# The front stage "fin": semaphores of the double-buffered skip loads, with the surrounding norm, routing and scatter pipeline

A Trainium2 kernel in raw Bass, reviewed for correctness before it was run.

## The reference

~~~python
import numpy as np
import jax
import jax.numpy as jnp
def _softmax(x, axis=-1):
    return jax.nn.softmax(x, axis=axis)
def _gelu(x):
    return jax.nn.gelu(x, approximate=True)
def _silu(x):
    return jax.nn.silu(x)
def _sigmoid(x):
    return jax.nn.sigmoid(x)
def _layernorm(x, axis=-1, eps=1e-05):
    m = jnp.mean(x, axis=axis, keepdims=True)
    v = jnp.var(x, axis=axis, keepdims=True)
    return (x - m) / jnp.sqrt(v + eps)
def _scatter_add(tgt, idx, src, axis=0):
    return tgt.at[idx].add(src)
def _segment_sum(src, seg, n):
    return jax.ops.segment_sum(src, seg, n)
kernel_name = 'mk_gps_d1_gnn_r8_c9d666'
def setup_inputs(seed: int=0):
    np.random.seed(seed)
    _w = jnp.asarray
    def _rec_inputs():
        import jax
        import jax.numpy as jnp
        _gk = jax.random.key(seed)
        x = -0.0003713 + 1 * jax.random.normal(jax.random.fold_in(_gk, 1), (6250, 256), jnp.float32)
        _s = jax.random.randint(jax.random.fold_in(_gk, 2), (50000,), 0, 6250, jnp.int32)
        _d = jax.random.randint(jax.random.fold_in(_gk, 3), (50000,), 0, 6250, jnp.int32)
        _loop = jnp.arange(6250, dtype=jnp.int32)
        src = jnp.concatenate([_s, _d, _loop])
        dst = jnp.concatenate([_d, _s, _loop])
        _o = jnp.argsort(dst, stable=True)
        src = src[_o]
        dst = dst[_o]
        edge_attr_194 = 0.000189139 + 1.00015 * jax.random.normal(jax.random.fold_in(_gk, 11), (106250, 194), jnp.float32)
        return (x, src, dst, edge_attr_194)
    x, src, dst, edge_attr_194 = _rec_inputs()
    def _L0_gnn_setup():
        import jax, jax.numpy as jnp
        import numpy as np
        N = 6250
        E = 31250
        IN = 256
        OUT = 256
        H = 4
        C = OUT // H
        MSG = 128
        TIME = 64
        ED = MSG + TIME + 2
        def _glorot(k, shape):
            return (jax.random.normal(k, shape, jnp.float32) / np.sqrt(shape[0])).astype(jnp.float32)
        def _tconv(x, src, dst, edge_attr, Wq, bq, Wk, bk, Wv, bv, We, Ws, bs):
            n = x.shape[0]
            q = (x @ Wq + bq).reshape(n, H, C)
            k = (x @ Wk + bk).reshape(n, H, C)
            v = (x @ Wv + bv).reshape(n, H, C)
            e = (edge_attr @ We).reshape(-1, H, C)
            kj = k[src] + e
            vj = v[src] + e
            logits = jnp.einsum('ehc,ehc->eh', q[dst], kj) / np.sqrt(C)
            m = jax.lax.stop_gradient(jax.ops.segment_max(logits, dst, num_segments=n))
            ex = jnp.exp(logits - m[dst])
            denom = jax.ops.segment_sum(ex, dst, num_segments=n)
            a = ex / (denom[dst] + 1e-16)
            agg = jax.ops.segment_sum(vj * a[:, :, None], dst, num_segments=n)
            return agg.reshape(n, H * C) + x @ Ws + bs
        ks = jax.random.split(jax.random.key(seed), 16)
        z = lambda: jnp.zeros((H * C,), jnp.float32)
        inp = {'x': jax.random.normal(ks[0], (N, IN), jnp.float32), 'edge_index': jax.random.randint(ks[1], (2, E), 0, N), 'edge_attr': jax.random.normal(ks[2], (E, ED), jnp.float32), 'Wq1': _glorot(ks[3], (IN, H * C)), 'bq1': z(), 'Wk1': _glorot(ks[4], (IN, H * C)), 'bk1': z(), 'Wv1': _glorot(ks[5], (IN, H * C)), 'bv1': z(), 'We1': _glorot(ks[6], (ED, H * C)), 'Ws1': _glorot(ks[7], (IN, H * C)), 'bs1': z(), 'Wq2': _glorot(ks[8], (OUT, H * C)), 'bq2': z(), 'Wk2': _glorot(ks[9], (OUT, H * C)), 'bk2': z(), 'Wv2': _glorot(ks[10], (OUT, H * C)), 'bv2': z(), 'We2': _glorot(ks[11], (ED, H * C)), 'Ws2': _glorot(ks[12], (OUT, H * C)), 'bs2': z()}
        return inp
    _L0_gnn_all = _L0_gnn_setup()
    _L0_gnn_in = {k: v for k, v in _L0_gnn_all.items() if k in ('Wq1', 'bq1', 'Wk1', 'bk1', 'Wv1', 'bv1', 'We1', 'Ws1', 'bs1', 'Wq2', 'bq2', 'Wk2', 'bk2', 'Wv2', 'bv2', 'We2', 'Ws2', 'bs2')}
    del _L0_gnn_all
    def _L0_mix_setup():
        import jax, jax.numpy as jnp
        import numpy as np
        HEADS = 4
        DIM_HEAD = 32
        key = jax.random.key(seed)
        k1, k2, k3 = jax.random.split(key, 3)
        B, L, D = (16, 1024, 256)
        hidden = HEADS * DIM_HEAD
        x = jax.random.normal(k1, (B, L, D), dtype=jnp.float32)
        W_qkv = jax.random.normal(k2, (D, 3 * hidden), dtype=jnp.float32) * D ** (-0.5)
        W_out = jax.random.normal(k3, (hidden, D), dtype=jnp.float32) * hidden ** (-0.5)
        b_out = jnp.zeros((D,), dtype=jnp.float32)
        return {'x': x, 'W_qkv': W_qkv, 'W_out': W_out, 'b_out': b_out}
    _L0_mix_all = _L0_mix_setup()
    _L0_mix_in = {k: v for k, v in _L0_mix_all.items() if k in ('W_qkv', 'W_out', 'b_out')}
    del _L0_mix_all
    def _L0_ffn_setup():
        import jax, jax.numpy as jnp
        import numpy as np
        E = 8
        K = 2
        D = 256
        H = 512
        DOUT = 256
        EPS = 1e-05
        key = jax.random.key(seed)
        ks = jax.random.split(key, 9)
        s = 0.02
        return {'x': jax.random.normal(ks[0], (4, 1024, D), jnp.float32), 'gamma': 1.0 + 0.05 * jax.random.normal(ks[1], (D,), jnp.float32), 'beta': 0.05 * jax.random.normal(ks[2], (D,), jnp.float32), 'Wr': 0.01 * jax.random.normal(ks[3], (D, E), jnp.float32), 'br': jnp.zeros((E,), jnp.float32), 'W1': s * jax.random.normal(ks[4], (E, D, H), jnp.float32), 'b1': s * jax.random.normal(ks[5], (E, H), jnp.float32), 'W2': s * jax.random.normal(ks[6], (E, H, DOUT), jnp.float32), 'b2': s * jax.random.normal(ks[7], (E, DOUT), jnp.float32)}
    _L0_ffn_all = _L0_ffn_setup()
    _L0_ffn_in = {k: v for k, v in _L0_ffn_all.items() if k in ('gamma', 'beta', 'Wr', 'br', 'W1', 'b1', 'W2', 'b2')}
    del _L0_ffn_all
    return {'x': x, 'src': src, 'dst': dst, 'edge_attr_194': edge_attr_194, 'L0_gnn_Wq1': _L0_gnn_in['Wq1'], 'L0_gnn_bq1': _L0_gnn_in['bq1'], 'L0_gnn_Wk1': _L0_gnn_in['Wk1'], 'L0_gnn_bk1': _L0_gnn_in['bk1'], 'L0_gnn_Wv1': _L0_gnn_in['Wv1'], 'L0_gnn_bv1': _L0_gnn_in['bv1'], 'L0_gnn_We1': _L0_gnn_in['We1'], 'L0_gnn_Ws1': _L0_gnn_in['Ws1'], 'L0_gnn_bs1': _L0_gnn_in['bs1'], 'L0_gnn_Wq2': _L0_gnn_in['Wq2'], 'L0_gnn_bq2': _L0_gnn_in['bq2'], 'L0_gnn_Wk2': _L0_gnn_in['Wk2'], 'L0_gnn_bk2': _L0_gnn_in['bk2'], 'L0_gnn_Wv2': _L0_gnn_in['Wv2'], 'L0_gnn_bv2': _L0_gnn_in['bv2'], 'L0_gnn_We2': _L0_gnn_in['We2'], 'L0_gnn_Ws2': _L0_gnn_in['Ws2'], 'L0_gnn_bs2': _L0_gnn_in['bs2'], 'L0_mix_W_qkv': _L0_mix_in['W_qkv'], 'L0_mix_W_out': _L0_mix_in['W_out'], 'L0_mix_b_out': _L0_mix_in['b_out'], 'L0_ffn_gamma': _L0_ffn_in['gamma'], 'L0_ffn_beta': _L0_ffn_in['beta'], 'L0_ffn_Wr': _L0_ffn_in['Wr'], 'L0_ffn_br': _L0_ffn_in['br'], 'L0_ffn_W1': _L0_ffn_in['W1'], 'L0_ffn_b1': _L0_ffn_in['b1'], 'L0_ffn_W2': _L0_ffn_in['W2'], 'L0_ffn_b2': _L0_ffn_in['b2']}
def reference(x, src, dst, edge_attr_194, L0_gnn_Wq1, L0_gnn_bq1, L0_gnn_Wk1, L0_gnn_bk1, L0_gnn_Wv1, L0_gnn_bv1, L0_gnn_We1, L0_gnn_Ws1, L0_gnn_bs1, L0_gnn_Wq2, L0_gnn_bq2, L0_gnn_Wk2, L0_gnn_bk2, L0_gnn_Wv2, L0_gnn_bv2, L0_gnn_We2, L0_gnn_Ws2, L0_gnn_bs2, L0_mix_W_qkv, L0_mix_W_out, L0_mix_b_out, L0_ffn_gamma, L0_ffn_beta, L0_ffn_Wr, L0_ffn_br, L0_ffn_W1, L0_ffn_b1, L0_ffn_W2, L0_ffn_b2):
    import jax
    import jax.numpy as jnp
    def _L0_gnn_ref(x, edge_index, edge_attr, Wq1, bq1, Wk1, bk1, Wv1, bv1, We1, Ws1, bs1, Wq2, bq2, Wk2, bk2, Wv2, bv2, We2, Ws2, bs2):
        import jax, jax.numpy as jnp
        import numpy as np
        N = 6250
        E = 31250
        IN = 256
        OUT = 256
        H = 4
        C = OUT // H
        MSG = 128
        TIME = 64
        ED = MSG + TIME + 2
        def _glorot(k, shape):
            return (jax.random.normal(k, shape, jnp.float32) / np.sqrt(shape[0])).astype(jnp.float32)
        def _tconv(x, src, dst, edge_attr, Wq, bq, Wk, bk, Wv, bv, We, Ws, bs):
            n = x.shape[0]
            q = (x @ Wq + bq).reshape(n, H, C)
            k = (x @ Wk + bk).reshape(n, H, C)
            v = (x @ Wv + bv).reshape(n, H, C)
            e = (edge_attr @ We).reshape(-1, H, C)
            kj = k[src] + e
            vj = v[src] + e
            logits = jnp.einsum('ehc,ehc->eh', q[dst], kj) / np.sqrt(C)
            m = jax.lax.stop_gradient(jax.ops.segment_max(logits, dst, num_segments=n))
            ex = jnp.exp(logits - m[dst])
            denom = jax.ops.segment_sum(ex, dst, num_segments=n)
            a = ex / (denom[dst] + 1e-16)
            agg = jax.ops.segment_sum(vj * a[:, :, None], dst, num_segments=n)
            return agg.reshape(n, H * C) + x @ Ws + bs
        src, dst = (edge_index[0], edge_index[1])
        h = jax.nn.relu(_tconv(x, src, dst, edge_attr, Wq1, bq1, Wk1, bk1, Wv1, bv1, We1, Ws1, bs1))
        return _tconv(h, src, dst, edge_attr, Wq2, bq2, Wk2, bk2, Wv2, bv2, We2, Ws2, bs2)
    def _L0_mix_ref(x, W_qkv, W_out, b_out):
        import jax, jax.numpy as jnp
        import numpy as np
        HEADS = 4
        DIM_HEAD = 32
        B, L, D = x.shape
        scale = DIM_HEAD ** (-0.5)
        qkv = jnp.einsum('bld,df->blf', x, W_qkv)
        qkv = qkv.reshape(B, L, 3, HEADS, DIM_HEAD)
        q = jnp.transpose(qkv[:, :, 0], (0, 2, 1, 3)) * scale
        k = jax.nn.softmax(jnp.transpose(qkv[:, :, 1], (0, 2, 1, 3)), axis=2)
        v = jnp.transpose(qkv[:, :, 2], (0, 2, 1, 3))
        context = jnp.einsum('bhld,bhle->bhde', k, v)
        out = jnp.einsum('bhde,bhld->bhle', context, q)
        out = jnp.transpose(out, (0, 2, 1, 3)).reshape(B, L, HEADS * DIM_HEAD)
        return jnp.einsum('blf,fd->bld', out, W_out) + b_out
    def _L0_ffn_ref(x, gamma, beta, Wr, br, W1, b1, W2, b2):
        import jax, jax.numpy as jnp
        import numpy as np
        E = 8
        K = 2
        D = 256
        H = 512
        DOUT = 256
        EPS = 1e-05
        mu = jnp.mean(x, axis=-1, keepdims=True)
        var = jnp.mean(jnp.square(x - mu), axis=-1, keepdims=True)
        xn = (x - mu) * jax.lax.rsqrt(var + EPS) * gamma + beta
        logits = jnp.einsum('bsd,de->bse', xn, Wr) + br
        top_vals, top_idx = jax.lax.top_k(logits, K)
        w = jax.nn.softmax(top_vals, axis=-1)
        w_full = jnp.einsum('bsk,bske->bse', w, jax.nn.one_hot(top_idx, E, dtype=w.dtype))
        y = jnp.zeros(x.shape[:-1] + (DOUT,), x.dtype)
        for e in range(E):
            h = jax.nn.gelu(jnp.einsum('bsd,dh->bsh', xn, W1[e]) + b1[e], approximate=False)
            y_e = jnp.einsum('bsh,hd->bsd', h, W2[e]) + b2[e]
            y = y + y_e * w_full[..., e, None]
        return y
    edge_index = jnp.stack([src, dst])
    xn = _layernorm(x, axis=-1)
    x = x + _L0_gnn_ref(xn, edge_index, edge_attr_194, L0_gnn_Wq1, L0_gnn_bq1, L0_gnn_Wk1, L0_gnn_bk1, L0_gnn_Wv1, L0_gnn_bv1, L0_gnn_We1, L0_gnn_Ws1, L0_gnn_bs1, L0_gnn_Wq2, L0_gnn_bq2, L0_gnn_Wk2, L0_gnn_bk2, L0_gnn_Wv2, L0_gnn_bv2, L0_gnn_We2, L0_gnn_Ws2, L0_gnn_bs2) + _L0_mix_ref(xn[None], L0_mix_W_qkv, L0_mix_W_out, L0_mix_b_out)[0]
    x = x + _L0_ffn_ref(_layernorm(x, axis=-1)[None], L0_ffn_gamma, L0_ffn_beta, L0_ffn_Wr, L0_ffn_br, L0_ffn_W1, L0_ffn_b1, L0_ffn_W2, L0_ffn_b2)[0]
    return x
_drawn_inputs = setup_inputs
def setup_inputs(seed=0):
    import zlib
    import numpy as np
    out = dict(_drawn_inputs(seed))
    spreads = {'L0_gnn_bq1': (0.0, 0.1),
     'L0_gnn_bk1': (0.0, 0.8),
     'L0_gnn_bv1': (0.0, 0.1),
     'L0_gnn_bs1': (0.0, 0.1),
     'L0_gnn_bq2': (0.0, 0.1),
     'L0_gnn_bk2': (0.0, 0.8),
     'L0_gnn_bv2': (0.0, 0.1),
     'L0_gnn_bs2': (0.0, 0.1),
     'L0_mix_b_out': (0.0, 0.1),
     'L0_ffn_br': (0.0, 0.1)}
    factors = {'L0_ffn_gamma': 8.0, 'L0_ffn_beta': 6.961, 'L0_ffn_b1': 8.0, 'L0_ffn_b2': 6.359}
    for name, (base, spread) in spreads.items():
        noise = np.random.default_rng([zlib.crc32(name.encode()), seed]).standard_normal(out[name].shape)
        drawn = base * np.exp(spread * noise) if base else spread * noise
        out[name] = jnp.asarray(drawn.astype(out[name].dtype))
    for name, factor in factors.items():
        out[name] = (out[name] * factor).astype(out[name].dtype)
    return out
~~~

## The kernel before

This version failed with a semaphore race:

~~~text
SemaphoreRace: DVE (I-52381) waits for semaphore $113 fin_s_sk0 >= 16, which can be met by SP (I-51027) (incremented it to 16) and also by SP (I-51034) (incremented it to 32): on hardware the wait may pass after either.
~~~

Parts that the change does not touch are left out, as marked.

~~~python
from contextlib import ExitStack
import concourse.bass as bass
from concourse import mybir
P = 128
D = 256
H = 4
C = D // H
ED = 194
EK = ED // 2
EP = 112
MH = 128
MC = 32
EX = 8
HID = 512
EPS = 1e-5
FEW = 255.0
FAR = 1e30
T, HT, LAG, RV = 20, 10, 36, 40
AHEAD = 5
PEEL, LOOP = 4, 10
A = D + H
CA = C + 1
# ... lines 23 to 26 left out
ALU = mybir.AluOpType
ACT = mybir.ActivationFunctionType
AX = mybir.AxisListType.X
# ... lines 30 to 45 left out
class Stage:
# ... lines 47 to 55 left out
    def sb(self, name, shape, dt=F32):
        return self.ctx.enter_context(self.nc.sbuf_tensor(f"{self.name}_{name}", shape, dt))
    def ps(self, name, shape, dt=F32):
        return self.ctx.enter_context(self.nc.psum_tensor(f"{self.name}_{name}", shape, dt))
    def sem(self, name):
        self.sems.append(self.nc.alloc_semaphore(f"{self.name}_{name}"))
# ... lines 62 to 88 left out
def plan(nc, z, g, src_t, dst_t, dst_first):
    U, NSP, NT = z.U, z.NSP, z.NT
    with Stage(nc, "plan") as st:
# ... lines 92 to 122 left out
        NTR = 2 * U
# ... lines 124 to 242 left out
def nodes(nc, z, g, layer, a):
    UB, NB, one = z.UB, z.NB, layer == 1
    with Stage(nc, f"nodes{layer}") as st:
        W = st.sb("W", [P, 2, 4 * D])
# ... lines 247 to 270 left out
        s_tr, s_xT, s_pj, s_ev, s_evm = (st.sem(n) for n in ("s_tr", "s_xT", "s_pj", "s_ev", "s_evm"))
        s_sk, s_step = st.sem("s_sk"), st.sem("s_step")
        NW = 4 + 4 + (1 if one else 0)
        LAG = min(2, UB)
        J_STAT, J_DEV = min(1, UB - 1), min(3, UB - 1)
# ... lines 276 to 295 left out
        def _(act):
            act.wait_ge(s_eps, 1)
            def store(i, j):
                b = i * UB + j
                act.wait_ge(s_ev, b + 1)
                act.dma_start(g.kvD[bass.ds(b * P, P), :], kvs[:, j, 0:2 * D]).then_inc(s_st[j], 16)
                act.dma_start((g.baseD if one else g.skipD)[bass.ds(b * P, P), :],
                              kvs[:, j, 2 * D:3 * D]).then_inc(s_st[j], 16)
            def deviation(i):
# ... lines 305 to 384 left out
        def _(dve):
# ... lines 386 to 434 left out
            def body(i, more):
                for j in range(UB):
# ... lines 437 to 444 left out
                    else:
                        ins.then_inc(s_sk, 1)
                        dve.wait_ge(s_sk, b + 1)
                        dve.wait_ge(s_r[j], 16 * i + 16)
                        nc.vector.tensor_tensor(kvs[:, j, 2 * D:3 * D], kvs[:, j, 2 * D:3 * D], res[:, j, :], ALU.add).then_inc(s_ev, 1)
# ... lines 450 to 454 left out
def mix(nc, z, g, a):
    UB, NB, N = z.UB, z.NB, z.N
    with Stage(nc, "mix") as st:
# ... lines 458 to 473 left out
        G = st.sb("G", [P, D])
        M = st.sb("M", [P, 2, D])
# ... lines 476 to 612 left out
def edges(nc, z, g, layer, a):
    NS, NCH = z.NS, z.NS // T
    with Stage(nc, f"edge{layer}") as st:
# ... lines 616 to 629 left out
        FB = st.sb("FB", [P, 2 * P])
        TT = st.sb("TT", [P, 32])
        X = st.sb("X", [P, 32])
        Y = st.sb("Y", [P, 40])
        R = st.sb("R", [P, 1])
        GX = st.sb("GX", [P, 32])
        GY = st.sb("GY", [P, 32])
# ... lines 637 to 659 left out
        NM = 12
# ... lines 661 to 850 left out
                    dve.wait_ge(s_m, past + k)
                here = kept
                for q in range(HT):
                    j = 2 * q
                    both = slice(j % HT, j % HT + 2)
                    bank = slice(j % 4, j % 4 + 2)
                    e = ps[:, bank, 0:D]
                    if here is None and lagged(c, j):
                        here = blocks(c * T + j - LAG)
                    if q == 3 and closed(c):
                        step(2)
                        nc.vector.transpose(TT[:, :], FB[:, 112:144]).then_inc(s_m, 1)
                    if q == 8 and closed(c):
                        dve.wait_ge(s_ex, c)
                        need(dve, s_acc, (c - 1) * T)
                        at = g.acc[:, bass.ds(here[0], 1), :].rearrange("p o (h k) -> p (o h) k", h=H)
                        nc.vector.tensor_tensor(at, at, fn[:, :].unsqueeze(2).to_broadcast([P, H, CA]), ALU.mult).then_inc(s_resc, 1)
                    if lagged(c, j):
                        if q == 8:
                            dve.wait_ge(s_resc, c)
                        add(c, j, here[0])
                    if main(c):
                        for k in (j % HT, j % HT + 1):
                            dve.wait_ge(s_kv[k], 32 * c + 16 * (j // HT) + 16)
                        dve.wait_ge(s_pe, c * T + j + 2)
                        nc.vector.tensor_tensor(kj[:, q % 2, :, :], kv[:, both, 0:D], e, ALU.add).then_inc(s_kj, 1)
                    if q == 5 and closed(c):
                        step(11)
                        nc.vector.tensor_tensor(Df[:, :], MT, B2[:, :], ALU.subtract).then_inc(s_D, 1)
                        nc.vector.scalar_tensor_tensor(out=dl[:, :], in0=GX[:, 15:16], scalar=B2[:, 0:1], in1=B2[:, 0:1],
                                                       op0=ALU.min, op1=ALU.subtract).then_inc(s_m, 1)
                    if q == 3 and closed(c):
                        step(4)
                        nc.vector.tensor_tensor_scan(X[:, 1:T + 1], wp[:, o, 0, :], TT[:, 0:T], R[:, 0:1], ALU.add, ALU.max).then_inc(s_m, 1)
                        nc.vector.tensor_tensor_scan(Y[:, T - 1::-1], wp[:, o, 1, rev], TT[:, T - 1::-1], -FAR, ALU.add, ALU.max).then_inc(s_m, 1)
                    if main(c):
                        need(dve, s_w, c * T + j - (RV - 2))
                        nc.vector.tensor_tensor(vj[:, p * T + j:p * T + j + 2, :], kv[:, both, D:2 * D], e, ALU.add).then_inc(s_vj, 1)
                    if q == 5 and closed(c):
                        step(12)
                        nc.vector.tensor_scalar(Ym[:, :], mask4[:, :], dl[:, 0:1], None, ALU.mult).then_inc(s_Y, 1)
                    if q == HT - 1 and not more:
                        then = None
                    elif lagged(c, j + 2):
                        then = blocks(c * T + j + 2 - LAG)
                    else:
                        then = None
                    if q == 3 and closed(c):
                        step(6)
                        nc.vector.tensor_copy(R[:, :], X[:, T:T + 1]).then_inc(s_m, 1)
                        nc.vector.transpose(GX[:, :], X[:, 0:32]).then_inc(s_m, 1)
                        nc.vector.transpose(GY[:, :], Y[:, 1:33]).then_inc(s_m, 1)
                    if lagged(c, j + 1):
                        add(c, j + 1, here[1])
                    here = then
                    if main(c):
                        dve.wait_ge(s_kj, c * HT + q + 1)
                        nc.vector.tensor_tensor(prod[:, q % 2, :, :], kj[:, q % 2, :, :], ps[:, bank, D:2 * D], ALU.mult).then_inc(s_prod, 1)
                    if q == 4 and closed(c):
                        step(8)
                        nc.vector.tensor_tensor_scan(F2[:, :], pen[:, o, 0, :], MT, GX[:, 15:16], ALU.add, ALU.max).then_inc(s_m, 1)
                    if q == 0:
                        if isinstance(c, int) and not 0 < c <= NCH:
                            pass
                        else:
                            reduce(c - 1, o, HT - 1)
                    elif main(c):
                        reduce(c, p, q - 1)
                    if j % HT == 0 and lagged(c, j + 6):
                        onehot(2 * c - (3 if j < HT else 2), 1 if j < HT else 0)
                    if q == 4 and closed(c):
                        step(10)
                        nc.vector.tensor_tensor_scan(B2[:, rev], pen[:, o, 1, rev], F2[:, rev], GY[:, 16:17], ALU.add, ALU.max).then_inc(s_m, 1)
                    if closed(c):
                        if q == 2:
                            dve.wait_ge(s_mt, c)
                            dve.wait_ge(s_pen[o], 80 * (u if p else u - 1) + 80)
                            nc.vector.tensor_tensor_scan(FB[:, 0:P], pen[:, o, 0, :], MT, -FAR, ALU.add, ALU.max).then_inc(s_m, 1)
                            nc.vector.tensor_tensor_scan(FB[:, 2 * P - 1:P - 1:-1], pen[:, o, 1, rev], MTr, -FAR, ALU.add, ALU.max).then_inc(s_m, 1)
                            nc.vector.tensor_copy(X[:, 0:1], R[:, :]).then_inc(s_m, 1)
                return here
            chunks(dve, chunk)
            dve.wait_ge(s_acc, NS)
            dve.sem_inc(s_step, 1)
def front(nc, z, g, a):
    UB, NB, NE, CAPT, NI = z.UB, z.NB, z.NE, z.CAPT, z.NB // z.UB
    with Stage(nc, "fin") as st:
        Wr = st.sb("Wr", [P, 2, EX])
        br = st.sb("br", [P, EX])
        gam = st.sb("gam", [P, 2])
        bet = st.sb("bet", [P, 2])
        eps = st.sb("eps", [P, 1])
        zr = st.sb("zr", [P, D])
        sk = st.sb("sk", [P, 2, UB, D])
        den = st.sb("den", [P, UB, H])
        rden = st.sb("rden", [P, UB, H])
        x1 = st.sb("x1", [P, UB, D])
        stat = st.sb("stat", [P, UB, 6])
        mv = st.sb("mv", [P, 2, UB, 2])
        sd = st.sb("sd", [P, 2, UB])
        rs = st.sb("rs", [P, 2, UB])
        rs1 = st.sb("rs1", [P, 2, UB])
        nb = st.sb("nb", [P, 2, UB])
        xn = st.sb("xn", [P, 2, UB, D])
        xT = st.sb("xT", [P, 4, 2, P])
        lg = st.sb("lg", [P, UB, EX])
        top = st.sb("top", [P, UB, 8])
        idx = st.sb("idx", [P, UB, 8], U32)
        pick = st.sb("pick", [P, 2, UB])
        dif = st.sb("dif", [P, NB])
        ex = st.sb("ex", [P, NB])
        ex1 = st.sb("ex1", [P, NB])
        e8i = st.sb("e8i", [P, EX], I32)
        e8 = st.sb("e8", [P, EX])
        base = st.sb("base", [P, EX])
        tri = st.sb("tri", [P, P])
        keep0 = st.sb("keep0", [P, EX, UB + 1])
        O = st.sb("O", [P, 2, UB, EX])
        B = st.sb("B", [P, 2, EX, UB + 1])
        S = st.sb("S", [P, 2, EX, UB + 1])
        T1 = st.sb("T1", [P, UB, EX])
        tmp = st.sb("tmp", [P, 2, UB, EX])
        posf = st.sb("posf", [P, 2, UB])
        cnt = st.sb("cnt", [P, EX])
        cnti = st.sb("cnti", [P, EX], I32)
        zrow = st.sb("zrow", [P, EX], I32)
        zrf = st.sb("zrf", [P, EX])
        tl = st.sb("tl", [P, EX])
        gap = st.sb("gap", [P, EX])
        end = st.sb("end", [P, EX])
        ti = st.sb("ti", [P, NE], I32)
        tf = st.sb("tf", [P, NE])
        ge = st.sb("ge", [P, 2, NE])
        et = st.sb("et", [P, NE])
        tr = st.sb("tr", [P, NE])
        pT = st.ps("pT", [P, 2, 2 * D])
        pl = st.ps("pl", [P, 2 * D])
        pr = st.ps("pr", [P, 2, 2 * D])
        s_w, s_eps, s_c, s_x1, s_mv, s_sd, s_xn, s_tr, s_xT, s_pl, s_lg, s_r, s_step = (
            st.sem(n) for n in ("s_w", "s_eps", "s_c", "s_x1", "s_mv", "s_sd", "s_xn", "s_tr", "s_xT", "s_pl", "s_lg", "s_r", "s_step"))
        s_sk = [st.sem(f"s_sk{j}") for j in range(UB)]
        s_st = [st.sem(f"s_st{j}") for j in range(UB)]
        s_sc = [st.sem(f"s_sc{j}") for j in range(UB)]
        s_io, s_zr, s_zs, s_big, s_B, s_mm, s_T, s_pos, s_run, s_cm, s_dif, s_exp, s_pad, s_spare = (
            st.sem(n) for n in ("s_io", "s_zr", "s_zs", "s_big", "s_B", "s_mm", "s_T", "s_pos", "s_run", "s_cm", "s_dif", "s_exp",
                                "s_pad", "s_spare"))
        block = st.block()
        @block.sync
        def _(sp):
            sp.dma_start(Wr[:, :, :], a["Wr"].rearrange("(c p) n -> p c n", p=P)).then_inc(s_w, 16)
            sp.dma_start(br[:, :], a["br"].partition_broadcast(P)).then_inc(s_w, 16)
            sp.dma_start(gam[:, :], a["gamma_T"]).then_inc(s_w, 16)
            sp.dma_start(bet[:, :], a["beta_T"]).then_inc(s_w, 16)
            def skips(i):
                for j in range(UB):
                    need(sp, s_xn, (i - 2) * UB + j + 1)
                    sp.dma_start(sk[:, i % 2, j, :], g.skipD[(i * UB + j) * P:(i * UB + j + 1) * P, :]).then_inc(s_sk[j], 16)
            skips(0)
            skips(1)
            for i in range(NI):
                for j in range(UB):
                    b = i * UB + j
                    sp.wait_ge(s_x1, b + 1)
                    sp.dma_start(g.x1D[b * P:(b + 1) * P, :], x1[:, j, :]).then_inc(s_st[j], 16)
                if i == 0:
                    for e in range(EX):
                        sp.dma_start(g.W1[:, e, :, :], a["W1"][e].rearrange("(c p) n -> p c n", p=P)).then_inc(s_big, 16)
                    sp.dma_start(g.b1[:, :, :], a["b1_T"]).then_inc(s_big, 16)
                    sp.dma_start(g.b2[:, :, :].rearrange("p e n -> p (e n)"), a["b2"].rearrange("e n -> (e n)").partition_broadcast(P)).then_inc(s_big, 16)
                if i == 2:
                    for e in range(EX):
                        sp.dma_start(g.W2[:, e, :, :], a["W2"][e].rearrange("(c p) n -> p c n", p=P)).then_inc(s_big, 16)
                if i + 2 < NI:
                    skips(i + 2)
            sp.wait_ge(s_zr, 1)
            rows = g.xsD.rearrange("(t p) d -> p t d", p=P)
            for k in range(EX):
                sp.dma_start(rows[:, EX * CAPT + k, :], zr[:, :]).then_inc(s_zs, 16)
            sp.wait_ge(s_pad, 1)
            first = table(nc, sp, zrow[0:1, :], (EX * CAPT - 1) * P)
            for e in range(EX):
                sp.dma_start(g.xsD[bass.ds(first[e], P), :], zr[:, :]).then_inc(s_zs, 16)
            sp.wait_ge(s_zs, 32 * EX)
            sp.wait_ge(s_big, 16 * (2 * EX + 2))
            for j in range(UB):
                sp.wait_ge(s_st[j], 16 * NI)
        @block.scalar
        def _(act):
            act.wait_ge(s_eps, 1)
            act.wait_ge(s_w, 64)
            def deviation(i, o):
                act.wait_ge(s_mv, 2 * i + o + 1)
                nc.scalar.activation(sd[:, o, :], mv[:, o, :, 1], ACT.Sqrt, bias=eps[:, 0:1]).then_inc(s_sd, 1)
            def normed(i, j):
                if i >= 2:
                    act.wait_ge(s_sc[j], 32 * (i - 1))
                    act.wait_ge(s_tr, (i - 2) * UB + j + 1)
                nc.scalar.activation(xn[:, i % 2, j, :], sk[:, i % 2, j, :], ACT.Identity, bias=nb[:, i % 2, j:j + 1],
                                     scale=rs1[:, i % 2, j:j + 1]).then_inc(s_xn, 1)
            def turned(i, j):
                b = i * UB + j
                act.wait_ge(s_tr, b + 1)
                need(act, s_pl, b - 3)
                for c in range(2):
                    ins = nc.scalar.activation(xT[:, b % 4, c, :], pT[:, b % 2, c * P:(c + 1) * P], ACT.Identity,
                                               bias=bet[:, c:c + 1], scale=gam[:, c:c + 1])
                ins.then_inc(s_xT, 1)
            for i in range(NI):
                deviation(i, 0)
                deviation(i, 1)
                act.wait_ge(s_r, 2 * i + 2)
                for j in range(UB):
                    normed(i, j)
                    if j >= 2:
                        turned(i, j - 2)
                for j in range(UB - 2, UB):
                    turned(i, j)
            act.wait_ge(s_dif, NI)
            nc.scalar.activation(ex[:, :], dif[:, :], ACT.Exp).then_inc(s_exp, 1)
        @block.gpsimd
        def _(pool):
            nc.gpsimd.iota(e8i[:, :], [[1, EX]], base=0, channel_multiplier=0).then_inc(s_io, 1)
            nc.gpsimd.iota(ti[:, :], [[1, NE]], base=0, channel_multiplier=0).then_inc(s_io, 1)
            nc.gpsimd.memset(zr[:, :], 0.0).then_inc(s_zr, 1)
            for i in range(NI):
                pool.wait_ge(s_pos, i + 1)
                pool.sem_inc(s_step, 1)
                for j in range(UB):
                    for k in range(2):
                        nc.gpsimd.indirect_dma_start(
                            out=g.xsD, out_offset=bass.IndirectOffsetOnAxis(ap=g.pos[:, i * UB + j, k:k + 1].bitcast(U32), axis=0),
                            in_=xn[:, i % 2, j, :], in_offset=None).then_inc(s_sc[j], 16)
            for j in range(UB):
                pool.wait_ge(s_sc[j], 32 * NI)
        @block.tensor
        def _(pe):
            pe.wait_ge(s_w, 64)
            def places(i):
                pe.wait_ge(s_B, i + 1)
                need(pe, s_T, i)
                out = pr[:, 0, 0:EX * UB].rearrange("p (e u) -> p e u", e=EX)
                nc.tensor.matmul(out, tri[:, :], B[:, i % 2, :, 1:UB + 1], start=True, stop=False)
                nc.tensor.matmul(out, g.ones[:, :], S[:, i % 2, :, 0:UB], start=False, stop=True).then_inc(s_mm, 1)
            for i in range(NI):
                if i > 0:
                    places(i - 1)
                for j in range(UB + 1):
                    if j < UB:
                        b = i * UB + j
                        pe.wait_ge(s_xn, b + 1)
                        need(pe, s_xT, b - 1)
                        for c in range(2):
                            ins = nc.tensor.transpose(pT[:, b % 2, c * P:(c + 1) * P], xn[:, i % 2, j, c * P:(c + 1) * P], g.ident[:, :])
                        ins.then_inc(s_tr, 1)
                    if j > 0:
                        u, b = j - 1, i * UB + j - 1
                        pe.wait_ge(s_xT, b + 1)
                        if u == 0:
                            need(pe, s_lg, i)
                        for c in range(2):
                            ins = nc.tensor.matmul(pl[:, u * EX:(u + 1) * EX], xT[:, b % 4, c, :], Wr[:, c, :], start=(c == 0), stop=(c == 1))
                        ins.then_inc(s_pl, 1)
            places(NI - 1)
            pe.wait_ge(s_run, 1)
            nc.tensor.matmul(pr[:, 1, 0:EX], g.ones[:, :], B[:, NI % 2, :, 0], start=True, stop=True).then_inc(s_cm, 1)
        @block.vector
        def _(dve):
            n = [0]
            def link(ins):
                n[0] += 1
                ins.then_inc(s_c, 1)
            def seen():
                dve.wait_ge(s_c, n[0])
            def linked(ins):
                link(ins)
                seen()
            nc.vector.memset(eps[:, :], EPS).then_inc(s_eps, 1)
            dve.wait_ge(s_io, 2)
            link(nc.vector.tensor_copy(e8[:, :], e8i[:, :]))
            link(nc.vector.tensor_copy(tf[:, :], ti[:, :]))
            link(nc.vector.tensor_scalar(tri[:, :], g.free[:, :], g.part[:, 0:1], None, ALU.is_gt))
            link(nc.vector.memset(keep0[:, :, :], 1.0))
            link(nc.vector.memset(B[:, 0, :, 0], 0.0))
            seen()
            link(nc.vector.tensor_scalar(base[:, :], e8[:, :], float(CAPT * P), None, ALU.mult))
            linked(nc.vector.memset(keep0[:, :, 0], 0.0))
            dve.wait_ge(s_w, 64)
            def choose(i):
                dve.wait_ge(s_pl, (i + 1) * UB)
                nc.vector.tensor_tensor(lg[:, :, :], pl[:, 0:UB * EX].rearrange("p (b e) -> p b e", e=EX),
                                        br[:, :].unsqueeze(1).to_broadcast([P, UB, EX]), ALU.add).then_inc(s_lg, 1)
                dve.wait_ge(s_lg, i + 1)
                for u in range(UB):
                    link(nc.vector.max(top[:, u, :], lg[:, u, :]))
                seen()
                for u in range(UB):
                    link(nc.vector.max_index(idx[:, u, :], top[:, u, :], lg[:, u, :]))
                nc.vector.tensor_tensor(dif[:, i * UB:(i + 1) * UB], top[:, :, 1], top[:, :, 0], ALU.subtract).then_inc(s_dif, 1)
                dve.wait_ge(s_dif, i + 1)
                seen()
            def count(i):
                linked(nc.vector.tensor_copy(pick[:, :, :], idx[:, :, 0:2].rearrange("p u k -> p k u")))
                linked(nc.vector.tensor_tensor(O[:, :, :, :], pick[:, :, :].unsqueeze(3).to_broadcast([P, 2, UB, EX]),
                                               e8[:, :].unsqueeze(1).unsqueeze(1).to_broadcast([P, 2, UB, EX]), ALU.is_equal))
                need(dve, s_mm, i - 1)
                linked(nc.vector.tensor_tensor(B[:, i % 2, :, 1:UB + 1].rearrange("p e u -> p u e"), O[:, 0, :, :], O[:, 1, :, :], ALU.add))
                nc.vector.tensor_tensor_scan(S[:, i % 2, :, :].rearrange("p e u -> p (e u)"), keep0[:, :, :].rearrange("p e u -> p (e u)"),
                                             B[:, i % 2, :, :].rearrange("p e u -> p (e u)"), 0.0, ALU.mult, ALU.add).then_inc(s_B, 1)
                dve.wait_ge(s_B, i + 1)
                ins = nc.vector.tensor_copy(B[:, (i + 1) % 2, :, 0], S[:, i % 2, :, UB])
                if i == NI - 1:
                    ins.then_inc(s_run, 1)
                else:
                    linked(ins)
            def place(i):
                dve.wait_ge(s_mm, i + 1)
                nc.vector.tensor_tensor(T1[:, :, :], pr[:, 0, 0:EX * UB].rearrange("p (e u) -> p u e", e=EX),
                                        base[:, :].unsqueeze(1).to_broadcast([P, UB, EX]), ALU.add).then_inc(s_T, 1)
                dve.wait_ge(s_T, i + 1)
                linked(nc.vector.tensor_tensor(tmp[:, :, :, :], O[:, :, :, :], T1[:, :, :].unsqueeze(1).to_broadcast([P, 2, UB, EX]), ALU.mult))
                linked(nc.vector.tensor_reduce(posf[:, :, :], tmp[:, :, :, :], AX, ALU.add))
                nc.vector.tensor_copy(g.pos[:, i * UB:(i + 1) * UB, :].rearrange("p b k -> p k b"), posf[:, :, :]).then_inc(s_pos, 1)
                dve.wait_ge(s_pos, i + 1)
            for i in range(NI):
                at = g.acc[:, i * UB:(i + 1) * UB, :]
                linked(nc.vector.tensor_scalar(den[:, :, :], heads(at, "p b (h k) -> p b h k")[:, :, :, C], 1e-16, None, ALU.add))
                linked(nc.vector.reciprocal(rden[:, :, :], den[:, :, :]))
                for j in range(UB):
                    need(dve, s_st[j], 16 * i)
                    link(nc.vector.tensor_tensor(x1[:, j, :].rearrange("p (h c) -> p h c", h=H),
                                                 heads(at[:, j, :], "p (h k) -> p h k")[:, :, 0:C],
                                                 rden[:, j, :].unsqueeze(2).to_broadcast([P, H, C]), ALU.mult))
                seen()
                for j in range(UB):
                    dve.wait_ge(s_sk[j], 16 * i + 16)
                    nc.vector.tensor_tensor(x1[:, j, :], x1[:, j, :], sk[:, i % 2, j, :], ALU.add).then_inc(s_x1, 1)
                dve.wait_ge(s_x1, (i + 1) * UB)
                for o, src in enumerate((x1, sk[:, i % 2, :, :])):
                    for j in range(UB):
                        link(nc.vector.bn_stats(stat[:, j, :], src[:, j, :]))
                    seen()
                    dve.sem_inc(s_spare, 1)
                    for j in range(UB):
                        ins = nc.vector.bn_aggr(mv[:, o, j, :], stat[:, j, :])
                    ins.then_inc(s_mv, 1)
                    if i > 0:
                        (choose, count)[o](i - 1)
                    dve.wait_ge(s_sd, 2 * i + o + 1)
                    if o == 0:
                        nc.vector.reciprocal(rs[:, i % 2, :], sd[:, 0, :]).then_inc(s_r, 1)
                        dve.wait_ge(s_r, 2 * i + 1)
                        for j in range(UB):
                            link(nc.vector.tensor_scalar(sk[:, i % 2, j, :], x1[:, j, :], mv[:, 0, j, 0:1], rs[:, i % 2, j:j + 1],
                                                         ALU.subtract, ALU.mult))
                        seen()
                    else:
                        need(dve, s_xn, (i - 1) * UB)
                        linked(nc.vector.reciprocal(rs1[:, i % 2, :], sd[:, 1, :]))
                        nc.vector.scalar_tensor_tensor(out=nb[:, i % 2, :], in0=mv[:, 1, :, 0], scalar=-1.0, in1=rs1[:, i % 2, :],
                                                       op0=ALU.mult, op1=ALU.mult).then_inc(s_r, 1)
                        dve.wait_ge(s_r, 2 * i + 2)
                if i > 0:
                    place(i - 1)
            choose(NI - 1)
            count(NI - 1)
            place(NI - 1)
            dve.wait_ge(s_cm, 1)
            linked(nc.vector.tensor_copy(cnt[:, :], pr[:, 1, 0:EX]))
            linked(nc.vector.tensor_tensor(zrf[:, :], cnt[:, :], base[:, :], ALU.add))
            nc.vector.tensor_copy(zrow[:, :], zrf[:, :]).then_inc(s_pad, 1)
            linked(nc.vector.tensor_scalar(cnti[:, :], cnt[:, :], float(P - 1), None, ALU.add))
            linked(nc.vector.tensor_scalar(cnti[:, :], cnti[:, :], 7, None, ALU.arith_shift_right))
            linked(nc.vector.tensor_copy(tl[:, :], cnti[:, :]))
            link(nc.vector.tensor_scalar(gap[:, :], tl[:, :], -1.0, float(CAPT), ALU.mult, ALU.add))
            link(nc.vector.tensor_copy(tr[:, :], tf[:, :]))
            link(nc.vector.memset(et[:, :], 0.0))
            linked(nc.vector.tensor_tensor_scan(end[:, :], g.ones[:, 0:EX], tl[:, :], 0.0, ALU.mult, ALU.add))
            for e in range(EX):
                linked(nc.vector.tensor_scalar(ge[:, e % 2, :], tf[:, :], end[:, e:e + 1], None, ALU.is_ge))
                if e < EX - 1:
                    link(nc.vector.tensor_tensor(et[:, :], et[:, :], ge[:, e % 2, :], ALU.add))
                linked(nc.vector.scalar_tensor_tensor(out=tr[:, :], in0=ge[:, e % 2, :], scalar=gap[:, e:e + 1], in1=tr[:, :],
                                                      op0=ALU.mult, op1=ALU.add))
            linked(nc.vector.tensor_scalar(tr[:, :], tr[:, :], float(P), None, ALU.mult))
            link(nc.vector.tensor_copy(g.etab[:, :], et[0:1, :]))
            link(nc.vector.tensor_copy(g.trow[:, :], tr[0:1, :]))
            dve.wait_ge(s_exp, 1)
            linked(nc.vector.tensor_scalar(ex1[:, :], ex[:, :], 1.0, None, ALU.add))
            linked(nc.vector.reciprocal(g.wt[:, 0, :], ex1[:, :]))
            linked(nc.vector.tensor_tensor(g.wt[:, 1, :], ex[:, :], g.wt[:, 0, :], ALU.mult))
def experts(nc, z, g, a):
    UE, NE, KH = 6, z.NE, HID // P
    with Stage(nc, "exp") as st:
        xr = st.sb("xr", [P, UE, D])
        xT = st.sb("xT", [P, 2, D])
        hT = st.sb("hT", [P, 2, HID])
        Ws = st.sb("Ws", [P, 2, D // P, HID])
        gam = st.sb("gam", [P, 2])
        bet = st.sb("bet", [P, 2])
        yo = st.sb("yo", [P, UE, D])
        pX = st.ps("pX", [P, 2, 2 * D])
        pH = st.ps("pH", [P, 2, HID])
        pY = st.ps("pY", [P, 2, 2 * D])
        s_tx, s_xT, s_ws, s_h, s_hT, s_y, s_yo, s_gb = (st.sem(n) for n in ("s_tx", "s_xT", "s_ws", "s_h", "s_hT", "s_y", "s_yo", "s_gb"))
        s_x = [st.sem(f"s_x{j}") for j in range(UE)]
        s_st = [st.sem(f"s_st{j}") for j in range(UE)]
        block = st.block()
        n_turns = NE // UE
        def piped(eng, stages):
            deep = max(d for d, _ in stages)
            def body(i):
                for j in range(UE):
                    for d, f in stages:
                        if j >= d:
                            f(i, j - d)
                        elif not isinstance(i, int) or i > 0:
                            f(i - 1, j - d + UE)
            turns(eng, n_turns, body, peel=2)
            for t in range(n_turns * UE, NE + deep):
                for d, f in stages:
                    if t - d < NE:
                        f((t - d) // UE, (t - d) % UE)
        @block.sync
        def _(sp):
            def body(i):
                for j in range(UE):
                    t = i * UE + j
                    need(sp, s_tx, t - UE + 1)
                    if not isinstance(t, int) or t < NE:
                        row = table(nc, sp, g.trow[0:1, bass.ds(t, 1)], (EX * z.CAPT + EX - 1) * P)[0]
                        sp.dma_start(xr[:, j, :], g.xsD[bass.ds(row, P), :]).then_inc(s_x[j], 16)
            sp.dma_start(gam[:, :], a["gamma_T"]).then_inc(s_gb, 16)
            sp.dma_start(bet[:, :], a["beta_T"]).then_inc(s_gb, 16)
            turns(sp, n_turns, body)
            body(n_turns)
        @block.gpsimd
        def _(pool):
            def stage(i, j):
                t = i * UE + j
                e = pool.value_load(g.etab[0:1, bass.ds(t, 1)], min_val=0, max_val=EX - 1)
                need(pool, s_h, t - 1)
                nc.gpsimd.tensor_copy(Ws[:, j % 2, :, :].rearrange("p c n -> p (c n)"),
                                      g.W1[:, bass.ds(e, 1), :, :].rearrange("p o c n -> p (o c n)")).then_inc(s_ws, 1)
            piped(pool, ((0, stage),))
        @block.tensor
        def _(pe):
            def expert(t):
                return pe.value_load(g.etab[0:1, bass.ds(t, 1)], min_val=0, max_val=EX - 1)
            def x_transpose(i, j):
                t = i * UE + j
                pe.wait_ge(s_x[j], 16 * i + 16)
                need(pe, s_xT, t - 1)
                for c in range(2):
                    ins = nc.tensor.transpose(pX[:, j % 2, c * P:(c + 1) * P], xr[:, j, c * P:(c + 1) * P], g.ident[:, :])
                ins.then_inc(s_tx, 1)
            def first(i, j):
                t = i * UE + j
                pe.wait_ge(s_xT, t + 1)
                pe.wait_ge(s_ws, t + 1)
                need(pe, s_hT, t - 1)
                for m in range(KH):
                    for c in range(2):
                        ins = nc.tensor.matmul(pH[:, j % 2, m * P:(m + 1) * P],
                                               Ws[:, j % 2, c, m * P:(m + 1) * P],
                                               xT[:, j % 2, c * P:(c + 1) * P], start=(c == 0), stop=(c == 1))
                ins.then_inc(s_h, 1)
            def second(i, j):
                t = i * UE + j
                e = expert(t)
                pe.wait_ge(s_hT, t + 1)
                need(pe, s_yo, t - 1)
                for c in range(KH):
                    ins = nc.tensor.matmul(pY[:, j % 2, 0:D], hT[:, j % 2, c * P:(c + 1) * P],
                                           g.W2[:, bass.ds(e, 1), c, :].rearrange("p o n -> p (o n)"), start=(c == 0), stop=(c == KH - 1))
                ins.then_inc(s_y, 1)
# ... lines 1326 to 1363 left out
def combine(nc, z, g, out):
    UB, NB = z.UB, z.NB
# ... lines 1366 to 1421 left out
GNN = [w + n for n in "12" for w in ("Wq", "bq", "Wk", "bk", "Wv", "bv", "We", "Ws", "bs")]
def build(nc, z, a, out):
    g = Record()
    def dram(name, shape, dt=F32):
        return nc.dram_tensor(name, shape, dt, kind="Internal").ap()
    def keep(ctx, name, shape, dt=F32):
        return ctx.enter_context(nc.sbuf_tensor(name, shape, dt))
    NP = z.NB * P
# ... lines 1430 to 1435 left out
    g.resD = dram("resD", (NP, D))
    g.skipD = dram("skipD", (NP, D))
    g.penD = dram("penD", (z.NSP, 2, P))
    g.whD = dram("whD", (2, z.NSP))
# ... lines 1440 to 1477 left out
def kernel(**inputs):
# ... lines 1479 to 1507 left out
    for n, v in lay.items():
        arrays[n + "_dram"] = v
        a[n] = nc.dram_tensor(n + "_dram", v.shape, mybir.dt.from_np(v.dtype), kind="ExternalInput").ap()
    out = nc.dram_tensor("out_dram", (z.NB * P, D), F32, kind="ExternalOutput").ap()
# ... lines 1512 to 1514 left out
~~~

## The change

The front stage finishes the attention output, adds the skip rows, normalises twice, routes every row to its two experts and scatters the normalised rows into `g.xsD`. Skip rows arrive in `sk`, which has two halves selected by `i % 2`, and the first two groups are prefetched before any compute. The change gives each half and column of `sk` its own semaphore, `s_sk[i % 2][j]`. The vector engine's wait now counts visits to that half, `16 * (i // 2) + 16`, so each wait names exactly one load.

~~~diff
--- before.py
+++ after.py
@@ -987,9 +987,9 @@
         pl = st.ps("pl", [P, 2 * D])
         pr = st.ps("pr", [P, 2, 2 * D])
         s_w, s_eps, s_c, s_x1, s_mv, s_sd, s_xn, s_tr, s_xT, s_pl, s_lg, s_r, s_step = (
             st.sem(n) for n in ("s_w", "s_eps", "s_c", "s_x1", "s_mv", "s_sd", "s_xn", "s_tr", "s_xT", "s_pl", "s_lg", "s_r", "s_step"))
-        s_sk = [st.sem(f"s_sk{j}") for j in range(UB)]
+        s_sk = [[st.sem(f"s_sk{h}_{j}") for j in range(UB)] for h in range(2)]
         s_st = [st.sem(f"s_st{j}") for j in range(UB)]
         s_sc = [st.sem(f"s_sc{j}") for j in range(UB)]
         s_io, s_zr, s_zs, s_big, s_B, s_mm, s_T, s_pos, s_run, s_cm, s_dif, s_exp, s_pad, s_spare = (
             st.sem(n) for n in ("s_io", "s_zr", "s_zs", "s_big", "s_B", "s_mm", "s_T", "s_pos", "s_run", "s_cm", "s_dif", "s_exp",
@@ -1003,9 +1003,9 @@
             sp.dma_start(bet[:, :], a["beta_T"]).then_inc(s_w, 16)
             def skips(i):
                 for j in range(UB):
                     need(sp, s_xn, (i - 2) * UB + j + 1)
-                    sp.dma_start(sk[:, i % 2, j, :], g.skipD[(i * UB + j) * P:(i * UB + j + 1) * P, :]).then_inc(s_sk[j], 16)
+                    sp.dma_start(sk[:, i % 2, j, :], g.skipD[(i * UB + j) * P:(i * UB + j + 1) * P, :]).then_inc(s_sk[i % 2][j], 16)
             skips(0)
             skips(1)
             for i in range(NI):
                 for j in range(UB):
@@ -1181,9 +1181,9 @@
                                                  heads(at[:, j, :], "p (h k) -> p h k")[:, :, 0:C],
                                                  rden[:, j, :].unsqueeze(2).to_broadcast([P, H, C]), ALU.mult))
                 seen()
                 for j in range(UB):
-                    dve.wait_ge(s_sk[j], 16 * i + 16)
+                    dve.wait_ge(s_sk[i % 2][j], 16 * (i // 2) + 16)
                     nc.vector.tensor_tensor(x1[:, j, :], x1[:, j, :], sk[:, i % 2, j, :], ALU.add).then_inc(s_x1, 1)
                 dve.wait_ge(s_x1, (i + 1) * UB)
                 for o, src in enumerate((x1, sk[:, i % 2, :, :])):
                     for j in range(UB):
~~~

## The check

The check is the build for the chip, then a run in the instruction-level simulator with its race detector on. The run must end, and the outputs must be finite and agree with the reference within bounds. The ways it can end:

A. it passes
B. a data race: two accesses to the same memory (SBUF, PSUM or DRAM) that nothing orders, a PSUM bank conflict among them
C. a semaphore race: a wait that different increments can meet, or an increment or clear that is not ordered with a wait and can change what the wait sees
D. deadlock or hang: instructions wait on each other for ever, whether the build finds the cycle, the simulator stops, or the run times out
E. NaN or inf turns up in an output or on the way
F. wrong values: finite, but they differ from the reference by more than the check allows
G. a read of memory that was never written or still holds another tile's data, or an access out of bounds
H. the build refuses the kernel: no space, an operand or instruction that the hardware rules do not allow, or a check of the builder such as low-precision accumulation
I. the chip stops the program with an error

## The review, before the run

The old message names I-51027 and I-51034, seven apart. This suggests UB = 7, hence NB = 49 and NI = 7 for 6250 rows.

**The changed semaphore.**
- `s_sk[h][j]` receives 16 from groups h, h+2, h+4 and so on. The wait at group i is `16 * (i // 2) + 16`: 16 for groups 0 and 1, 32 for groups 2 and 3, 64 for group 6. The counts match.
- The load of group i needs `s_xn >= (i - 2) * UB + j + 1`. `normed(i-2, j)` follows the vector engine's use of that slot, so only one load per semaphore is in flight. The same wait covers the overwrite of `sk`.
- Nested lists are harmless, because `st.sem` records each semaphore itself. `s_sk0` was $113 and comes right after the thirteen names made first. The stage's 55 semaphores therefore end near $155, below 256.

**Other DMA semaphores in this stage.**
- `s_w` (64), `s_big` (16·18) and `s_zs` (32·8) are waited for in total only. Safe.
- `s_st[j]`: store i follows `s_x1`, which follows `need(dve, s_st[j], 16 * i)`. One store is in flight. Safe.
- `s_sc[j]` is indexed by j alone, while `xn` has two halves. This is the layout that `s_sk` had before the change.

**Working out `s_sc`.** Pool adds 32 per group and column with two scatters. It is gated only by `pool.wait_ge(s_pos, i + 1)` and does not wait for `s_sc` until the end. ScalarE, in `normed(i, j)`, waits `s_sc[j] >= 32 * (i - 1)`.

Take i = 2: the wait is for 32, meaning group 0's two scatters. Group 1's scatters take the semaphore to 48 and 64. They are released by `place(1)`, which the vector engine runs at the end of its trip 2.

Before `place(1)` raises `s_pos`, the vector engine has waited, among others, for:
- `s_sd >= 6`, which is `deviation(2, 1)`;
- `s_r >= 6`, its own increment;
- `s_mm >= 2`, which is `places(1)`, run on PE before any trip-2 transpose.

None of these, and no other wait of the vector engine up to there, depends on `normed(2, j)`. ScalarE reaches `normed(2, 0)` on the same `s_r >= 6` that precedes `place(1)`. Pool may therefore issue group 1's scatter for column j before ScalarE's wait for 32 has passed.

The gap is widest at j = 6, where ScalarE has run six `normed` and four `turned` calls first. Group 0's scatters need not be complete either, since nothing on Pool waits for them.

The Trainium skill's DMA page ("DMA: Bandwidth & Descriptors") warns of this case: two DMAs in flight on one semaphore let a later one's engine increments fill the count. A wait for 32 can then be met while a group 0 scatter still reads `xn[:, 0, j, :]`, which ScalarE is about to overwrite. The old report objected to the same structure: DMAs from one queue, with the later increment not ordered after the wait.

**Checked and found safe.**
- `pT`: two banks, `need(pe, s_xT, b - 1)`. `xT`: four slots, `need(act, s_pl, b - 3)`.
- `pl`: PE rewrites it after `s_lg >= i`. `pr` bank 0: rewritten after `s_T`; bank 1 is separate.
- `B`, `S`: `need(dve, s_mm, i - 1)`. Column 0 is initialised by the memset, then by `count`.
- `rs1`, `nb`: `need(dve, s_xn, (i - 1) * UB)`. `stat`, `mv` and `sd` are closed by the `s_mv`/`s_sd` handshake.
- `xr` in experts: one semaphore per slot, and the reload waits for `s_tx`.
- No cycle: of ScalarE's work, trip i on DVE needs nothing later than trip i−1 work from `turned`, plus `deviation(i, o)`.

**Least trusted place.** `act.wait_ge(s_sc[j], 32 * (i - 1))` deserves the least trust. The remaining doubt is whether the detector flags it when the simulated scatter lands after the wait. Combine and part of experts are not shown.

Chances: A 0.15, B 0.06, C 0.70, D 0.02, E 0.01, F 0.03, G 0.01, H 0.01, I 0.01.

Forecast: C

## The result

The version failed with a semaphore race.

~~~text
SemaphoreRace: Pool (I-51708) increments semaphore 134:fin_s_sc0 from 32 to 48 and is not ordered after Activation (I-51389)'s wait for it >= 32, which can be met by Pool (I-51664) (incremented it to 16), Pool (I-51667) (incremented it to 32) and also by Pool (I-51667) (incremented it to 32) and this update: on hardware the wait may pass after either.
~~~

## The repair

A later version passed the same check. Against the failing version:

~~~diff
--- before.py
+++ after.py
@@ -984,19 +984,19 @@
         et = st.sb("et", [P, NE])
         tr = st.sb("tr", [P, NE])
         pT = st.ps("pT", [P, 2, 2 * D])
         pl = st.ps("pl", [P, 2 * D])
         pr = st.ps("pr", [P, 2, 2 * D])
         s_w, s_eps, s_c, s_x1, s_mv, s_sd, s_xn, s_tr, s_xT, s_pl, s_lg, s_r, s_step = (
             st.sem(n) for n in ("s_w", "s_eps", "s_c", "s_x1", "s_mv", "s_sd", "s_xn", "s_tr", "s_xT", "s_pl", "s_lg", "s_r", "s_step"))
         s_sk = [[st.sem(f"s_sk{h}_{j}") for j in range(UB)] for h in range(2)]
         s_st = [st.sem(f"s_st{j}") for j in range(UB)]
-        s_sc = [st.sem(f"s_sc{j}") for j in range(UB)]
+        s_sc = [[st.sem(f"s_sc{h}_{j}") for j in range(UB)] for h in range(2)]
         s_io, s_zr, s_zs, s_big, s_B, s_mm, s_T, s_pos, s_run, s_cm, s_dif, s_exp, s_pad, s_spare = (
             st.sem(n) for n in ("s_io", "s_zr", "s_zs", "s_big", "s_B", "s_mm", "s_T", "s_pos", "s_run", "s_cm", "s_dif", "s_exp",
                                 "s_pad", "s_spare"))
         block = st.block()
         @block.sync
         def _(sp):
             sp.dma_start(Wr[:, :, :], a["Wr"].rearrange("(c p) n -> p c n", p=P)).then_inc(s_w, 16)
             sp.dma_start(br[:, :], a["br"].partition_broadcast(P)).then_inc(s_w, 16)
             sp.dma_start(gam[:, :], a["gamma_T"]).then_inc(s_w, 16)
@@ -1037,19 +1037,19 @@
         @block.scalar
         def _(act):
             act.wait_ge(s_eps, 1)
             act.wait_ge(s_w, 64)
             def deviation(i, o):
                 act.wait_ge(s_mv, 2 * i + o + 1)
                 nc.scalar.activation(sd[:, o, :], mv[:, o, :, 1], ACT.Sqrt, bias=eps[:, 0:1]).then_inc(s_sd, 1)
             def normed(i, j):
                 if i >= 2:
-                    act.wait_ge(s_sc[j], 32 * (i - 1))
+                    act.wait_ge(s_sc[i % 2][j], 32 * (i // 2))
                     act.wait_ge(s_tr, (i - 2) * UB + j + 1)
                 nc.scalar.activation(xn[:, i % 2, j, :], sk[:, i % 2, j, :], ACT.Identity, bias=nb[:, i % 2, j:j + 1],
                                      scale=rs1[:, i % 2, j:j + 1]).then_inc(s_xn, 1)
             def turned(i, j):
                 b = i * UB + j
                 act.wait_ge(s_tr, b + 1)
                 need(act, s_pl, b - 3)
                 for c in range(2):
                     ins = nc.scalar.activation(xT[:, b % 4, c, :], pT[:, b % 2, c * P:(c + 1) * P], ACT.Identity,
@@ -1073,21 +1073,22 @@
             nc.gpsimd.iota(ti[:, :], [[1, NE]], base=0, channel_multiplier=0).then_inc(s_io, 1)
             nc.gpsimd.memset(zr[:, :], 0.0).then_inc(s_zr, 1)
             for i in range(NI):
                 pool.wait_ge(s_pos, i + 1)
                 pool.sem_inc(s_step, 1)
                 for j in range(UB):
                     for k in range(2):
                         nc.gpsimd.indirect_dma_start(
                             out=g.xsD, out_offset=bass.IndirectOffsetOnAxis(ap=g.pos[:, i * UB + j, k:k + 1].bitcast(U32), axis=0),
-                            in_=xn[:, i % 2, j, :], in_offset=None).then_inc(s_sc[j], 16)
-            for j in range(UB):
-                pool.wait_ge(s_sc[j], 32 * NI)
+                            in_=xn[:, i % 2, j, :], in_offset=None).then_inc(s_sc[i % 2][j], 16)
+            for h in range(2):
+                for j in range(UB):
+                    pool.wait_ge(s_sc[h][j], 32 * len(range(h, NI, 2)))
         @block.tensor
         def _(pe):
             pe.wait_ge(s_w, 64)
             def places(i):
                 pe.wait_ge(s_B, i + 1)
                 need(pe, s_T, i)
                 out = pr[:, 0, 0:EX * UB].rearrange("p (e u) -> p e u", e=EX)
                 nc.tensor.matmul(out, tri[:, :], B[:, i % 2, :, 1:UB + 1], start=True, stop=False)
                 nc.tensor.matmul(out, g.ones[:, :], S[:, i % 2, :, 0:UB], start=False, stop=True).then_inc(s_mm, 1)
~~~

## Why

The fault lies in how ScalarE learns that the scatters have finished reading `xn`. `xn` has two halves, selected by `i % 2`, but `s_sc = [st.sem(f"s_sc{j}") for j in range(UB)]` gives both halves of column j one semaphore.

Pool issues two scatters per group and column, each ending in `.then_inc(s_sc[j], 16)`. It is held back only by `pool.wait_ge(s_pos, i + 1)`. Before overwriting a half, ScalarE runs `act.wait_ge(s_sc[j], 32 * (i - 1))`.

**The trip.** The message's wait is for 32. 32·(i − 1) = 32 gives i = 2, and `fin_s_sc0` gives j = 0, so this is `normed(2, 0)`. It is meant to wait for group 0's two scatters.

I-51664 and I-51667 take the semaphore to 16 and 32, which makes them group 0, column 0, k = 0 and 1. Their numbers are 3 apart. With UB = 7, a group is 14 scatters, or 42 numbers if all are spaced alike, and the wait and `sem_inc` add 2. 51664 + 44 = 51708, so I-51708 is group 1, column 0, k = 0.

UB = 7 also fits the semaphore numbers. `s_sk0` was 113, and 14 `s_sk` plus 7 `s_st` put `s_sc0` at 134.

**Why nothing orders them.** VectorE raises `s_r` to 6 in its trip 2 and then runs `place(1)`, whose `s_pos` increment releases group 1's scatters. ScalarE passes `act.wait_ge(s_r, 2 * i + 2)` on the same 6 and then reaches `normed(2, 0)`. `place(1)` also needs `s_mm` at 2, which PE's `places(1)` gives before any transpose of trip 2. So I-51708 can be issued before ScalarE's wait has passed.

The message lists two ways to reach 32: I-51664 with I-51667, or I-51667 with I-51708. In the second, the first scatter need not have finished with `xn[:, 0, 0, :]`.

In the simulated run the update went "from 32 to 48", so group 0's two scatters of column 0 had landed by then. The check objects to the missing order, not to a value seen wrong.

**The repair.** Three lines belong together: the two-level `s_sc` list, the increment on `s_sc[i % 2][j]`, and the wait `act.wait_ge(s_sc[i % 2][j], 32 * (i // 2))`. At i = 2 the wait is for 32 on half 0, and group 1 now increments half 1.

The next increment on half 0 belongs to group 2. It needs `place(2)`, hence `places(2)`, which PE runs after the transposes of trip 2. Those wait for `s_xn`, which `normed(2, j)` raises after its own wait. So only the intended group can meet each wait. This cures the fault and does not merely silence the check.

The new closing loop on Pool keeps the final totals right for split semaphores: with NI = 7 it waits for 128 on half 0 and 96 on half 1. It is bookkeeping that the split needs and does not itself remove the race. Every line of the repair concerns `s_sc`.

The earlier `s_sk` change is not the cause. It cleared the previous message, and the same pattern was next to be reported. The message names column 0 only; whether the other columns would have been reported is not shown, though the same lines serve them all.

## On a chip

It could do harm on a chip: if the wait passes early, ScalarE may overwrite a row block of `xn` that a group 0 scatter is still reading, and wrong rows can then go to `g.xsD`. The Trainium skill's DMA page says that all 16 engines post increments separately on this path and reports stale data when two DMAs in flight shared one semaphore; for example, 11 engines that have each finished three scatters give 33 while another has finished none. How likely that timing is in this kernel is not shown.

## The review in hindsight

The review was right in letter and in place. The deciding step was to compare `s_sc` with the layout just repaired: "`s_sc[j]` is indexed by j alone, while `xn` has two halves." It then worked i = 2 with numbers: a wait for 32, with group 1 taking the semaphore to 48 and 64. It also showed that `place(1)` waits for nothing that `normed(2, j)` does. The tool named that semaphore, that wait and the step from 32 to 48.

Its remaining doubt, whether the detector flags a scatter that lands after the wait, is largely answered by the message. The increment came at 32, after group 0's two scatters of column 0 had landed, and was still reported because no order existed; the message does not say whether the wait had already passed. Its remark that the gap is widest at j = 6 was not needed, since column 0 was enough.

## What to carry to other kernels

When a semaphore race is cured by splitting one semaphore per buffer half, look in the same stage for every other DMA semaphore that serves a double buffer but is indexed by column only. For each, ask whether the next DMA that increments it can be issued before the earlier wait has passed; if so, the wait may not say which DMA finished. A run in which the values arrive in the right order does not clear it, because the detector asks for an ordering. After the split, recount each wait per half and the closing totals as well.
